# Start-up sequence of the two-layer graph kernel: input load order, the store of the first batch's normalised rows in pieces, placement of the Vector engine's wait on the zero-row store, and removal of a semaphore

A Trainium2 kernel in raw Bass, reviewed for correctness before it was run.

## The reference

~~~python
import numpy as np
import jax
import jax.numpy as jnp
def _softmax(x, axis=-1):
    return jax.nn.softmax(x, axis=axis)
def _gelu(x):
    return jax.nn.gelu(x, approximate=True)
def _silu(x):
    return jax.nn.silu(x)
def _sigmoid(x):
    return jax.nn.sigmoid(x)
def _layernorm(x, axis=-1, eps=1e-5):
    m = jnp.mean(x, axis=axis, keepdims=True)
    v = jnp.var(x, axis=axis, keepdims=True)
    return (x - m) / jnp.sqrt(v + eps)
def _scatter_add(tgt, idx, src, axis=0):
    return tgt.at[idx].add(src)
def _segment_sum(src, seg, n):
    return jax.ops.segment_sum(src, seg, n)
kernel_name = 'mk_adj_preln_d2_adj_256_403b32'
def setup_inputs(seed: int = 0):
    np.random.seed(seed)
    _w = jnp.asarray
    def _rec_inputs():
        import jax
        import jax.numpy as jnp
        _gk = jax.random.key(seed)
        x = -0.0005146 + 1 * jax.random.normal(jax.random.fold_in(_gk, 1), (8, 2048, 256), jnp.float32)
        _a = jax.random.bernoulli(jax.random.fold_in(_gk, 2), 0.015625, (8, 2048, 2048))
        _a = jnp.logical_or(_a, jnp.swapaxes(_a, -1, -2))
        _a = jnp.logical_or(_a, jnp.eye(2048, dtype=bool))
        adj = _a.astype(jnp.int32)
        return x, adj
    x, adj = _rec_inputs()
    def _L0_gnn_setup():
        import jax, jax.numpy as jnp
        import numpy as np
        B, N, C, OUT, S = (4, 2048, 256, 256, 25)
        DENSITY = 0.008
        key = jax.random.key(seed)
        kA, kX, kW = jax.random.split(key, 3)
        A = jax.random.bernoulli(kA, DENSITY, (B, N, N)).astype(jnp.int32)
        X = jax.random.normal(kX, (B, N, C), dtype=jnp.float32)
        W = jax.random.normal(kW, (2 * C, OUT), dtype=jnp.float32) * np.float32(1.0 / np.sqrt(2 * C))
        b = jnp.zeros((OUT,), dtype=jnp.float32)
        return {'A': A, 'X': X, 'W': W, 'b': b}
    _L0_gnn_all = _L0_gnn_setup()
    _L0_gnn_in = {k: v for k, v in _L0_gnn_all.items() if k in ('W', 'b', )}
    del _L0_gnn_all
    def _L1_gnn_setup():
        import jax, jax.numpy as jnp
        import numpy as np
        NEG_INF = -1000000000000.0
        ALPHA = 0.2
        key = jax.random.key(seed)
        k1, k2, k3, k4, k5 = jax.random.split(key, 5)
        B, N, Cin, Cout = (8, 2048, 256, 256)
        x = jax.random.normal(k1, (B, N, Cin), dtype=jnp.float32)
        mask = jax.random.randint(k2, (B, N, N), 0, 2, dtype=jnp.int32)
        W = jax.random.normal(k3, (Cout, Cin), dtype=jnp.float32) * Cin ** (-0.5)
        a = jax.random.normal(k4, (2, Cout), dtype=jnp.float32) * Cout ** (-0.5)
        bias = jax.random.normal(k5, (Cout,), dtype=jnp.float32)
        return {'x': x, 'mask': mask, 'W': W, 'a': a, 'bias': bias}
    _L1_gnn_all = _L1_gnn_setup()
    _L1_gnn_in = {k: v for k, v in _L1_gnn_all.items() if k in ('W', 'a', 'bias', )}
    del _L1_gnn_all
    return {
        "x": x,
        "adj": adj,
        "L0_gnn_W": _L0_gnn_in["W"],
        "L0_gnn_b": _L0_gnn_in["b"],
        "L1_gnn_W": _L1_gnn_in["W"],
        "L1_gnn_a": _L1_gnn_in["a"],
        "L1_gnn_bias": _L1_gnn_in["bias"],
    }
def reference(x, adj, L0_gnn_W, L0_gnn_b, L1_gnn_W, L1_gnn_a, L1_gnn_bias):
    import jax
    import jax.numpy as jnp
    def _L0_gnn_ref(A, X, W, b):
        import jax, jax.numpy as jnp
        import numpy as np
        B, N, C, OUT, S = (4, 2048, 256, 256, 25)
        DENSITY = 0.008
        mask = A != 0
        neg_inf = jnp.float32(-jnp.inf)
        pri = -jnp.arange(N, dtype=jnp.float32)
        scores = jnp.where(mask, pri, neg_inf)
        vals, idx = jax.lax.top_k(scores, S)
        valid = vals > neg_inf
        feats = jax.vmap(lambda x, i: x[i])(X, idx)
        feats = jnp.where(valid[..., None], feats, neg_inf)
        agg = feats.max(axis=2)
        degree = mask.sum(axis=-1)
        agg = jnp.where((degree <= S)[..., None], jnp.maximum(agg, 0.0), agg)
        h = jnp.concatenate([X, agg], axis=-1)
        out = jax.nn.relu(jnp.einsum('bnf,fo->bno', h, W) + b)
        return out
    def _L1_gnn_ref(x, mask, W, a, bias):
        import jax, jax.numpy as jnp
        import numpy as np
        NEG_INF = -1000000000000.0
        ALPHA = 0.2
        hidden = jnp.einsum('bni,oi->bno', x, W)
        av = jnp.einsum('bno,ko->bnk', hidden, a)
        attn1, attn2 = (av[..., 0], av[..., 1])
        attn = attn1[:, :, None] + attn2[:, None, :]
        attn = jax.nn.leaky_relu(attn, negative_slope=ALPHA)
        attn = jnp.where(mask > 0, attn, attn + NEG_INF)
        attn = jax.nn.softmax(attn, axis=-1)
        out = jnp.einsum('bnm,bmo->bno', attn, hidden) + bias
        return out
    h = jnp.maximum(_layernorm(x, axis=-1), 0.0)
    x = x + _L0_gnn_ref(adj, h, L0_gnn_W, L0_gnn_b)
    h = jnp.maximum(_layernorm(x, axis=-1), 0.0)
    x = x + _L1_gnn_ref(h, adj, L1_gnn_W, L1_gnn_a, L1_gnn_bias)
    return x
_drawn_inputs = setup_inputs
def setup_inputs(seed=0):
    import zlib
    import numpy as np
    out = dict(_drawn_inputs(seed))
    spreads = {'L0_gnn_b': (0.0, 0.1)}
    factors = {'L1_gnn_a': 2.941}
    for name, (base, spread) in spreads.items():
        noise = np.random.default_rng([zlib.crc32(name.encode()), seed]).standard_normal(out[name].shape)
        drawn = base * np.exp(spread * noise) if base else spread * noise
        out[name] = jnp.asarray(drawn.astype(out[name].dtype))
    for name, factor in factors.items():
        out[name] = (out[name] * factor).astype(out[name].dtype)
    return out
~~~

## The kernel before

This version passed the check below.

Parts that the change does not touch are left out, as marked.

~~~python
from contextlib import ExitStack
import numpy as np
import concourse.bass as bass
from concourse import mybir
ALU = mybir.AluOpType
ACT = mybir.ActivationFunctionType
AX = mybir.AxisListType
BF16 = mybir.dt.bfloat16
F32 = mybir.dt.float32
I32 = mybir.dt.int32
P = 128
B, N, C = 8, 2048, 256
S = 25
T = 4
QR = T * P
ROWS = B * N
QUADS = ROWS // QR
QB = N // QR
NJ = N // P
LAG = QB
AHEAD = QB + 1
TRING = 2 * QB
RING = 2 * QB
GB = 8
NG = N // GB
TOP = 32
HW = C + 4
KC = C // P
EPS = 1e-5
SLOPE = 0.2
BIG = float(2 ** 40)
RISE = 1.0 - SLOPE
FAR = float(2 ** 60)
LONE = BIG - float(np.float32(RISE)) * FAR
PADKEY = -1000.0
ZERO_ROW = TRING * QR
C_ID, C_BASE, C_J, C_POW, C_PK, C_CODE = 0, P, P + NG, P + NG + GB, P + NG + 2 * GB, P + NG + 2 * GB + P // GB
C_ALL = C_CODE + 2 * QUADS
STEPS = {
    "index": (-1, QUADS - 2),
    "load_index": (0, QUADS - 3),
    "table": (0, QUADS - 1 - AHEAD),
    "table_rows": (1, QUADS - AHEAD),
    "gather": (0, QUADS - 2),
# ... lines 45 to 47 left out
LAST = QUADS - 1
KNOWN = (QB - 1) * (T // 2)
TASKS = [(LAST - 4, 0, NJ // 2), (LAST - 3, 0, KNOWN), (LAST - 2, 0, KNOWN),
         (LAST - 3, KNOWN, NJ // 2 - KNOWN), (LAST - 1, 0, NJ // 2),
         (LAST - 2, KNOWN, NJ // 2 - KNOWN), (LAST, 0, NJ // 2)]
FINISHED = [LAST - 4, LAST - 3, LAST - 1, LAST - 2, LAST]
TASK_AT = [NJ // 2 * (LAST - 4) + sum(n for _, _, n in TASKS[:k]) for k in range(len(TASKS))]
def shape_constants():
# ... lines 56 to 62 left out
    for q in range(QUADS):
        base = N * (q // QB % (TRING // QB) + 1)
        c[:, C_CODE + 2 * q] = base
        c[:, C_CODE + 2 * q + 1] = ZERO_ROW - base
# ... lines 67 to 92 left out
def two_layers(nc, x, adj, w0, b0, w1, a1, bias1, consts, out, table, xmid, nmask):
    rows = lambda ap: ap.rearrange("b n c -> (b n) c")
    x_r, adj_r, out_r = rows(x), rows(adj), rows(out)
    quad = lambda ap, q: ap[bass.ds(q * QR, QR), :].rearrange("(t p) c -> p t c", p=P)
    tile = lambda ap, q, t: ap[bass.ds(q * QR + t * P, P), :]
    with ExitStack() as ctx:
        def sb(name, shape, dt):
            return ctx.enter_context(nc.sbuf_tensor(name, shape, dt))
        def psum(name, shape, dt):
            return ctx.enter_context(nc.psum_tensor(name, shape, dt))
        def sem(name):
            return ctx.enter_context(nc.semaphore(name))
# ... lines 105 to 123 left out
        nm_q = sb("nm_q", [P, T, N], BF16)
        adj_i = sb("adj_i", [P, 2, N], I32)
        nm_t = sb("nm_t", [P, 2, N], BF16)
        nm_x = sb("nm_x", [P, 2, N // 2], BF16)
# ... lines 128 to 166 left out
        rden = sb("rden", [P, T], F32)
        amax_q = sb("amax_q", [P, QB, T], F32)
        nmax_p = sb("nmax_p", [P, 2, T], F32)
        sum_p = sb("sum_p", [P, 2, T], F32)
# ... lines 171 to 180 left out
        x_first = near[:, 0, 0:NJ, :]
        h_first = near[:, 1, 0:NJ, :]
        near_b = near[:, :, :, :].rearrange("p a k c -> p (a k c)").bitcast(BF16)[:, 0:2 * T * N]
        nm_near = near_b.rearrange("p (t n) -> p t n", n=N)
        nm_adj = adj_i[:, :, :].rearrange("p a n -> p (a n)").bitcast(BF16).rearrange("p (t n) -> p t n", n=N)
        nm_of = {LAST - 4: nm_q[:, :, :], LAST - 3: nm_adj, LAST - 2: nm_q[:, :, :],
                 LAST - 1: nm_near[:, 0:T, :], LAST: nm_near[:, T:2 * T, :]}
        nm_x_f = nm_x[:, :, :].rearrange("p a n -> p (a n)").bitcast(F32)
        key_f = key[:, :, :].rearrange("p u g -> p (u g)")
        key2_b = key2[:, :, :].rearrange("p u g -> p (u g)").bitcast(BF16)
        a1_rows = [a1_b[:, :], nm_x_f[:, 0:QR], key_f[:, 0:QR]]
        diag_last = nm_x_f[:, QR:2 * QR]
        m_rows = [m_r[:, :], nm_t[0:3, 1, 0:QR], key2_b[0:3, 0:QR]]
        junk_last = nm_t[:, 0, :]
        part = {LAST - 3: x_ln, LAST - 2: h_ln}
        a2_of = lambda a: a2_all[:, a % RING // QB * N:(a % RING // QB + 1) * N]
        diag = lin[:, 0, :].rearrange("p (t c) -> p t c", t=T)
        w1_n = wgt_flat[:, 0:KC * C].rearrange("p (k c) -> p k c", k=KC)
        bias_row = wgt_flat[0:1, KC * C:KC * C + C]
        a_rows = wgt_flat[0:2, KC * C + C:KC * C + 2 * C]
        cat_t = h2_t[:, 0, :]
        zeros = agg[0:1, :]
        cst_in, w_in = sem("cst_in"), sem("w_in")
        first_in = [sem(f"first_in{i}") for i in range(QB)]
        first_out = sem("first_out")
        xln_in, h_in, x_in, x1_in = sem("xln_in"), sem("h_in"), sem("x_in"), sem("x1_in")
        adj_in = [sem("adj_in0"), sem("adj_in1")]
        nm_in = sem("nm_in")
        near_in = [sem("near_in0"), sem("near_in1")]
        zero_out, table_out, x1_out, out_out = sem("zero_out"), sem("table_out"), sem("x1_out"), sem("out_out")
        fill_out = sem("fill_out")
        nm_out = [sem("nm_out0"), sem("nm_out1")]
        set_done = sem("set_done")
        set_act = sem("set_act")
        set_pe = sem("set_pe")
        b1_full, b1_free = sem("b1_full"), sem("b1_free")
        b2_full, b2_free = sem("b2_full"), sem("b2_free")
        ix_step = sem("ix_step")
        idx_ready = sem("idx_ready")
        nm_made = sem("nm_made")
        nmx_made = sem("nmx_made")
        packed = sem("packed")
        agg_made = sem("agg_made")
        x1_made = sem("x1_made")
        ln_step = sem("ln_step")
        ln1_ready, ln2_ready = sem("ln1_ready"), sem("ln2_ready")
        h_made = sem("h_made")
        first_ready, first_made = sem("first_ready"), sem("first_made")
        h2_made = sem("h2_made")
        proj_pe = sem("proj_pe")
        h2t_made = sem("h2t_made")
        hid_made = sem("hid_made")
        a2_made = sem("a2_made")
        as_step = sem("as_step")
        diag_made, m_made = sem("diag_made"), sem("m_made")
        as_act = sem("as_act")
        pen_made = sem("pen_made")
        lin_made = sem("lin_made")
        arg_made = sem("arg_made")
        wgt_made = sem("wgt_made")
        wgt_used = sem("wgt_used")
        af_step = sem("af_step")
        nm_adj_in, nm_near_in = sem("nm_adj_in"), sem("nm_near_in")
        acc_read = sem("acc_read")
        cols_made = sem("cols_made")
        dist_made = sem("dist_made")
        scale_made = sem("scale_made")
        out_made = sem("out_made")
        block = ctx.enter_context(nc.Block())
        def schedule(engine, step):
            edges = sorted({s for first, last in STEPS.values() for s in (max(first, 0), last + 1)})
            for lo, hi in zip(edges, edges[1:]):
                stages = {kind for kind, (first, last) in STEPS.items() if first <= lo <= last}
                if hi - lo == 1:
                    step(lo, lo, stages)
                else:
                    with engine.Fori(lo, hi) as s:
                        step(s, lo, stages)
        @block.sync
        def _(sp):
            sp.dma_start(cst[:, :], consts).then_inc(cst_in, 16)
            batch0 = lambda ap: ap[0:N, :].rearrange("(t p) c -> p t c", p=P)
            sp.dma_start(adj_i[:, 0, :], tile(adj_r, 0, 0)).then_inc(adj_in[0], 16)
            sp.dma_start(adj_i[:, 1, :], tile(adj_r, 0, 1)).then_inc(adj_in[1], 16)
            for i in range(QB):
                sp.dma_start(x_first[:, i * T:(i + 1) * T, :], quad(x_r, i)).then_inc(first_in[i], 16)
            sp.dma_start(x_ln[:, :, :], quad(x_r, QB)).then_inc(xln_in, 16)
            sp.wait_ge(set_done, 1)
            sp.dma_start(table[ZERO_ROW:ZERO_ROW + 1, :], zeros).then_inc(zero_out, 16)
            sp.dma_start(w1_n, w1.rearrange("(k p) i -> p k i", p=P)).then_inc(w_in, 16)
            sp.dma_start(a_rows, a1).then_inc(w_in, 16)
            sp.dma_start(bias_row, bias1.rearrange("(a d) -> a d", a=1)).then_inc(w_in, 16)
            sp.dma_start(b0_row[:, :], b0.rearrange("(a d) -> a d", a=1)).then_inc(w_in, 16)
            sp.dma_start(w0_sb[:, :, :], w0.rearrange("(k p) o -> p k o", p=P)).then_inc(w_in, 16)
            sp.dma_start(table[N:2 * N, :], x_r[0:N, :]).then_inc(fill_out, 16)
            def store_table(q):
                sp.wait_ge(h_made, T * (q - QB) + T)
                sp.nop(nofuse=True)
                sp.dma_start(quad(table, q % TRING), h_ln[:, :, :]).then_inc(table_out, 16)
            def load_x_ln(q):
                sp.wait_ge(table_out, 16 * (q - QB))
                sp.nop(nofuse=True)
                sp.dma_start(x_ln[:, :, :], quad(x_r, q)).then_inc(xln_in, 16)
            def load_adj(q, t):
                if not (isinstance(q, int) and q == 0 and t < 2):
                    sp.wait_ge(nm_made, T * q + t - 1)
                    sp.nop(nofuse=True)
                sp.dma_start(adj_i[:, t % 2, :], tile(adj_r, q, t)).then_inc(adj_in[t % 2], 16)
            load_adj(0, 2)
            load_adj(0, 3)
            sp.wait_ge(first_made, NJ)
            sp.dma_start(batch0(table), h_first).then_inc(first_out, 16)
            load_adj(1, 0)
            load_adj(1, 1)
            sp.wait_ge(first_out, 16)
            sp.wait_ge(fill_out, 16)
            store_table(QB)
            sp.wait_ge(nm_out[0], 32)
            sp.wait_ge(nm_out[1], 32)
            sp.dma_start(nm_q[:, :, :], quad(nmask, 0)).then_inc(nm_in, 16)
            def step(s, lo, stages):
                a = s - LAG
                if "gather" in stages:
                    if lo > 0:
                        sp.wait_ge(x1_made, T * s)
                        sp.nop(nofuse=True)
                    sp.dma_start(h_q[:, :, :], quad(table, s % TRING)).then_inc(h_in, 16)
                    sp.dma_start(x_q[:, :, :], quad(x_r, s)).then_inc(x_in, 16)
                if "attend" in stages:
                    sp.dma_start(o_q[:, :, :], quad(xmid, a)).then_inc(x1_in, 16)
                if "index" in stages:
                    load_adj(s + 1, 2)
                    load_adj(s + 1, 3)
                if "table_rows" in stages:
                    store_table(s - 1 + AHEAD)
                if "table" in stages:
                    load_x_ln(s + AHEAD)
                if "load_index" in stages:
                    load_adj(s + 2, 0)
                    load_adj(s + 2, 1)
                if "attend" in stages:
                    sp.wait_ge(pen_made, NJ * (a + 1))
                    sp.nop(nofuse=True)
                    for u in range(2):
                        sp.wait_ge(nm_out[u], 16 * 2 * (a + 2))
                        sp.nop(nofuse=True)
                    sp.dma_start(nm_q[:, :, :], quad(nmask, a + 1)).then_inc(nm_in, 16)
                if "attend" in stages:
                    sp.wait_ge(out_made, a + 2)
                    sp.nop(nofuse=True)
                    sp.dma_start(quad(out_r, a), o_q[:, :, :]).then_inc(out_out, 16)
                if "gather" in stages:
                    sp.wait_ge(x1_made, T * s + T)
                    sp.nop(nofuse=True)
                    sp.dma_start(quad(xmid, s), x1_q[:, :, :]).then_inc(x1_out, 16)
                if "attend" in stages:
                    sp.wait_ge(out_out, 16 * (a + 1))
                    sp.nop(nofuse=True)
                if "gather" in stages:
                    sp.wait_ge(x1_out, 16 * (s + 1))
                    sp.nop(nofuse=True)
            schedule(sp, step)
            def attended(a):
                n = LAST - 4 + FINISHED.index(a)
                sp.wait_ge(out_made, n + 2)
                sp.dma_start(quad(out_r, a), o_q[:, :, :]).then_inc(out_out, 16)
                sp.wait_ge(out_out, 16 * (n + 1))
            sp.wait_ge(x1_made, T * LAST)
            sp.dma_start(h_q[:, :, :], quad(table, LAST % TRING)).then_inc(h_in, 16)
            sp.dma_start(x_q[:, :, :], quad(x_r, LAST)).then_inc(x_in, 16)
            sp.dma_start(o_q[:, :, :], quad(xmid, LAST - 4)).then_inc(x1_in, 16)
            sp.wait_ge(nm_made, T * QUADS)
            for u in range(2):
                sp.wait_ge(nm_out[u], 16 * 2 * QUADS)
            sp.dma_start(nm_adj, quad(nmask, LAST - 3)).then_inc(nm_adj_in, 16)
            sp.wait_ge(pen_made, NJ * (LAST - 3))
            sp.dma_start(nm_q[:, :, :], quad(nmask, LAST - 2)).then_inc(nm_in, 16)
            attended(LAST - 4)
            sp.wait_ge(agg_made, T * QUADS + 2)
            sp.dma_start(nm_near, nmask[(LAST - 1) * QR:QUADS * QR, :].rearrange("(t p) n -> p t n", p=P)
                         ).then_inc(nm_near_in, 16)
            sp.wait_ge(x1_made, T * QUADS)
            sp.dma_start(quad(xmid, LAST), x1_q[:, :, :]).then_inc(x1_out, 16)
            sp.wait_ge(x1_out, 16 * QUADS)
            for a in FINISHED[1:]:
                sp.dma_start(o_q[:, :, :], quad(xmid, a)).then_inc(x1_in, 16)
                attended(a)
            sp.wait_ge(zero_out, 16)
            sp.wait_ge(table_out, 16 * (QUADS - QB))
            sp.wait_ge(nm_out[0], 16 * 2 * QUADS)
            sp.wait_ge(nm_out[1], 16 * 2 * QUADS)
            sp.wait_ge(x1_out, 16 * QUADS)
            sp.wait_ge(out_out, 16 * QUADS)
        @block.gpsimd
        def _(pool):
            pool.wait_ge(zero_out, 16)
            pool.wait_ge(first_out, 16)
            pool.wait_ge(fill_out, 16)
            def step(s, lo, stages):
                if "gather" not in stages:
                    return
                if lo > 0:
                    pool.wait_ge(table_out, 16 * s if "table_rows" in stages else 16 * (QUADS - QB))
                for t in range(T):
                    if t % 2 == 0:
                        pool.wait_ge(idx_ready, 2 * s + t // 2 + 1)
                    pool.wait_ge(agg_made, T * s + t + 1)
                    pool.nop(nofuse=True)
                    for k in range(S):
                        pool.indirect_dma_start(
                            out=near[:, t % 2, k, :], out_offset=None, in_=table,
                            in_offset=bass.IndirectOffsetOnAxis(ap=idx[:, t, k:k + 1], axis=0),
                        ).then_inc(near_in[t % 2], 16)
            schedule(pool, step)
            step(LAST, LAST, {"gather"})
        @block.scalar
        def _(act):
            b1 = bank1_uses()
            act.wait_ge(cst_in, 16)
            nc.scalar.activation(ident_b[:, :], ident, ACT.Copy)
            nc.scalar.activation(neg_ident[:, :], ident, ACT.Copy, scale=-1.0)
            nc.scalar.activation(pack_w[:, :], cst[:, C_PK:C_PK + P // GB], ACT.Copy).then_inc(set_act, 1)
            def setup_weights():
                act.wait_ge(set_pe, 1)
                nc.scalar.activation(w1_t[:, :, 0:C], bank1[:, :].rearrange("p (k c) -> p k c", k=KC),
                                     ACT.Copy).then_inc(set_act, 1)
                act.wait_ge(set_pe, 2)
                nc.scalar.activation(a_t[:, :, :], bank1[:, 0:2 * KC].rearrange("p (k c) -> p k c", k=KC),
                                     ACT.Copy).then_inc(set_act, 1)
                act.wait_ge(set_pe, 3)
                nc.scalar.activation(w1_t[:, :, C:C + 2], bank1[:, 0:2 * KC].rearrange("p (k c) -> p k c", k=KC),
                                     ACT.Copy).then_inc(set_act, 1)
                act.wait_ge(set_pe, 4)
                nc.scalar.activation(bias_b[:, :], bank1[:, 0:C], ACT.Copy)
                act.wait_ge(set_act, 4)
                act.wait_ge(set_done, 2)
                for k in range(KC):
                    ins = nc.scalar.activation(wa2_b[:, k, :], ones_f[:, :], ACT.Copy,
                                               scale=w1_t[:, k, C + 1:C + 2])
                ins.then_inc(set_act, 1)
            def index_masks(q, pair, first):
                for u in range(2):
                    t = 2 * pair + u
                    act.wait_ge(adj_in[u], 16 * (2 * q + pair + 1))
                    if not (first and pair == 0):
                        act.wait_ge(nm_out[u], 16 * (2 * q + pair))
                    nc.scalar.activation(nm_t[:, u, :], adj_i[:, u, :], ACT.Relu, bias=BIG_B, scale=-BIG
                                         ).then_inc(nm_made, 1)
                for u in range(2):
                    t = 2 * pair + u
                    act.wait_ge(nm_made, T * q + t + 1)
                    act.dma_start(tile(nmask, q, t), nm_t[:, u, :]).then_inc(nm_out[u], 16)
            def index_half(q, pair, half, first):
                h = 4 * pair + half
# ... lines 435 to 440 left out
            def normalise(q, first_col, src, dst, ready, made):
                act.wait_ge(ready, q + 1)
                for t in range(T):
                    c = first_col + t
                    nc.scalar.activation(dst[:, t, :], src[:, t, :], ACT.Relu, bias=shift[:, c:c + 1],
                                         scale=rstd[:, c:c + 1]).then_inc(made, 1)
            def project(q, normalised=h2_q, between=lambda: None):
                normalise(q, T, x1_q, normalised, ln2_ready, h2_made)
                act.wait_ge(proj_pe, 2 * q + 1)
# ... lines 450 to 488 left out
            def last_quad():
# ... lines 490 to 495 left out
                for k in range(len(TASKS)):
# ... lines 497 to 517 left out
                    if k == 1:
                        project(LAST, x_q, lambda: task_setup(2))
                        act.wait_ge(b1_free, b1.n + 1)
                        act.sem_inc(a2_made, 1)
# ... lines 522 to 526 left out
            def step(s, lo, stages):
# ... lines 528 to 543 left out
                if "attend" in stages:
                    act.wait_ge(b1_free, b1.n + 1)
                    act.wait_ge(out_made, a + 1)
                    nc.scalar.activation(a2_row, a2_all[:, bass.ds((a % RING) // QB * N, N)], ACT.Copy
                                         ).then_inc(a2_made, 1)
                if "project" in stages:
                    hidden(s - 1)
                if "table_rows" in stages:
                    normalise(s, 0, x_ln, h_ln, ln1_ready, h_made)
                gathered()
                if "index" in stages:
                    index_masks(s + 1, 1, False)
                if "attend" in stages:
                    row_scores(a1_b[:, :])
                    row_maxima(m_r[:, :])
                    act.wait_ge(b1_free, b1.n + 1)
                    leaky(NJ // 2 * a, 0, a1_b[:, :])
                gathered()
                for c in range(4):
                    attended(c, c)
                gathered()
                for c in range(4, 8):
                    attended(c)
                gathered()
            act.sem_inc(b1_free, 1)
            act.wait_ge(set_done, 3)
            BIG_B = big_c[:, :]
            b1.start(-1, -1)
            index_masks(0, 0, True)
            for half in range(4):
                index_half(0, 0, half, True)
            act.wait_ge(first_ready, 1)
            for t in range(NJ):
                nc.scalar.activation(h_first[:, t, :], x_first[:, t, :], ACT.Relu, bias=shift[:, t:t + 1],
                                     scale=rstd[:, t:t + 1]).then_inc(first_made, 1)
            index_masks(0, 1, True)
            for half in range(4):
                index_half(0, 1, half, True)
            normalise(0, 0, x_ln, h_ln, ln1_ready, h_made)
            setup_weights()
            schedule(act, step)
            b1.start(LAST, LAST)
            last_quad()
        @block.vector
        def _(dve):
            b2 = bank2_uses()
            nc.vector.memset(agg[:, :], 0.0).then_inc(set_done, 1)
            nc.vector.memset(ones_f[:, :], 1.0).then_inc(set_done, 1)
            nc.vector.memset(big_c[:, :], BIG).then_inc(set_done, 1)
            nc.vector.memset(ones_b[:, :], 1.0)
            nc.vector.memset(hid[:, :, 0:1], 1.0)
            dve.wait_ge(cst_in, 16)
            nc.vector.tensor_copy(pow_i[:, :], cst[:, C_POW:C_POW + GB]).then_inc(set_done, 1)
            dve.wait_ge(set_done, 4)
            dve.sem_inc(agg_made, 2)
            dve.sem_inc(b2_free, 1)
            dve.sem_inc(arg_made, 2)
            dve.sem_inc(out_made, 1)
            dve.wait_ge(zero_out, 16)
            def statistics(cols, sources, ready, arrived=lambda c: None):
                lo, hi = cols
                chain, cnt = ln_step, Count()
                for c, src in sources:
                    arrived(c)
                    ins = nc.vector.bn_stats(stat[:, c, :], src)
                ins.then_inc(chain, 1)
                dve.wait_ge(chain, cnt.next())
                for c, _ in sources:
                    ins = nc.vector.bn_aggr(mv[:, c, :], stat[:, c, :])
                ins.then_inc(chain, 1)
                dve.wait_ge(chain, cnt.next())
                v, y, n = var[:, lo:hi], rstd[:, lo:hi], nwt[:, lo:hi]
                nc.vector.tensor_scalar(v, mv[:, lo:hi, 1], EPS, None, ALU.add).then_inc(chain, 1)
                dve.wait_ge(chain, cnt.next())
                nc.vector.tensor_scalar(rsq_i[:, lo:hi], v.bitcast(I32), 1, None, ALU.arith_shift_right
                                        ).then_inc(chain, 1)
                dve.wait_ge(chain, cnt.next())
                nc.vector.tensor_scalar(y.bitcast(I32), rsq_i[:, lo:hi], -1.0, float(0x5F3759DF), ALU.mult, ALU.add
                                        ).then_inc(chain, 1)
                dve.wait_ge(chain, cnt.next())
                for _ in range(3):
                    nc.vector.tensor_tensor(n, y, y, ALU.mult).then_inc(chain, 1)
                    dve.wait_ge(chain, cnt.next())
                    nc.vector.scalar_tensor_tensor(n, n, -0.5, v, ALU.mult, ALU.mult).then_inc(chain, 1)
                    dve.wait_ge(chain, cnt.next())
                    nc.vector.scalar_tensor_tensor(y, n, 1.5, y, ALU.add, ALU.mult).then_inc(chain, 1)
                    dve.wait_ge(chain, cnt.next())
                nc.vector.scalar_tensor_tensor(shift[:, lo:hi], mv[:, lo:hi, 0], -1.0, y, ALU.mult, ALU.mult
                                               ).then_inc(ready, 1)
                dve.sem_clear(chain)
            def table_alone():
                dve.wait_ge(xln_in, 16)
                dve.wait_ge(first_made, NJ)
                statistics((0, T), [(t, x_ln[:, t, :]) for t in range(T)], ln1_ready)
            def statistics_of_step(s, stages):
                dve.wait_ge(x1_made, T * s + T)
                if "table" in stages:
                    dve.wait_ge(xln_in, 16 * (s + 2))
                    cols, src = (0, 2 * T), [(t, x_ln[:, t, :]) for t in range(T)]
                else:
                    cols, src = (T, 2 * T), []
                src = src + [(T + t, x1_q[:, t, :]) for t in range(T)]
                statistics(cols, src, ln2_ready)
                if "table" in stages:
                    dve.wait_ge(ln2_ready, s + 1)
                    dve.sem_inc(ln1_ready, 1)
            def top_rounds(src, ix_n):
                for r in range(TOP // 8):
                    seen = []
# ... lines 653 to 729 left out
            def column_scores(a, lo=0, hi=NJ):
                batch = (a % RING) // QB
                scores = hid[:, bass.ds(batch * NJ + lo, hi - lo), C + 2]
                nc.vector.tensor_scalar(a2_slope[:, lo:hi], scores, SLOPE, None, ALU.mult)
                return nc.vector.tensor_scalar(a2_rise[:, lo:hi], scores, RISE, None, ALU.mult)
            def attend_setup(a, lo):
# ... lines 736 to 741 left out
                column_scores(a)
                row_setup(a, diag, as_n, lambda: None)
            def row_setup(a, diagonals, as_n, between, amax=amax[:, :], nmax=nmax[:, :]):
                nc.vector.tensor_copy(a1_c[:, :], hid[:, bass.ds((a % RING) * T, T), C + 1]).then_inc(as_step, 1)
# ... lines 746 to 841 left out
            def last_quad():
# ... lines 843 to 850 left out
                def largest_all(a, as_n):
# ... lines 852 to 854 left out
                    dve.wait_ge(as_step, as_n.next())
                def setup(k, as_n, between=lambda: None, nmax=nmax[:, :]):
                    a = TASKS[k][0]
                    row_setup(a, diagonals, as_n, between, amax_q[:, a - first, :], nmax)
# ... lines 859 to 869 left out
                dve.wait_ge(packed, 2 * T * QUADS)
                dve.wait_ge(table_out, 16 * (QUADS - QB))
                as_n = Count()
                dve.wait_ge(nm_in, 16 * (LAST - 3))
                dve.wait_ge(hid_made, LAST - 3)
                largest(a2_of(LAST - 4), nm_of[LAST - 4], junk_last, range(T), as_n)
                column_scores(LAST - 4)
                row_setup(LAST - 4, diagonals, as_n, lambda: None)
                maximum(LAST, 0)
                def meanwhile():
# ... lines 880 to 891 left out
                task(0, 3)
                setup(1, as_n, lambda: task(0, 4), nmax_p[:, 0, :])
                task(0, 5, 6)
                maximum(LAST, 2)
# ... lines 896 to 919 left out
                column_scores(first, 2 * KNOWN, NJ)
                setup(3, as_n, lambda: task(2, 2))
                distance(0)
                task(2, 3)
# ... lines 924 to 938 left out
                task(4, 2)
                setup(5, as_n, lambda: task(4, 3))
                distance(1)
                as_n = Count()
# ... lines 943 to 956 left out
            def step(s, lo, stages):
                b2.start(s, lo)
                a = s - LAG
                def attended(*chunks):
                    if "attend" in stages:
                        for c in chunks:
                            chunk(a, c)
                def gathered(t):
                    if "gather" in stages:
                        maximum(s, t)
                def finished(t):
                    if "gather" in stages:
                        residual0(s, t, lo)
                if "index" in stages:
                    index_words(s + 1)
                gathered(0)
                if "attend" in stages:
                    attend_setup(a, lo)
                finished(0)
                gathered(1)
                attended(0)
                if "index" in stages:
                    def between():
                        finished(1)
                        attended(1)
                    index_rest(s + 1, 0, between)
                else:
                    finished(1)
                    attended(1)
                attended(2, 3)
                gathered(2)
                if "index" in stages:
                    index_words(s + 1)
                attended(4)
                finished(2)
                attended(5, 6, 7)
                gathered(3)
                if "attend" in stages:
                    attend_end(a, near_out)
                finished(3)
                if "gather" in stages:
                    statistics_of_step(s, stages)
                if "index" in stages and lo < LAST - 1:
                    index_rest(s + 1, 1, lambda: None)
            near_out = wgt_flat[:, 0:T * C].rearrange("p (t c) -> p t c", t=T)
            b2.start(-1, -1)
            statistics((0, NJ), [(t, x_first[:, t, :]) for t in range(NJ)], first_ready,
                       lambda c: dve.wait_ge(first_in[c // T], 16))
            index_words(0)
            index_rest(0, 0, lambda: None)
            table_alone()
            index_words(0)
            index_rest(0, 1, lambda: None)
            schedule(dve, step)
            b2.start(LAST, LAST)
            last_quad()
        @block.tensor
        def _(pe):
            b1, b2 = bank1_uses(), bank2_uses()
            def setup_weights():
                pe.wait_ge(w_in, 80)
                pe.wait_ge(cst_in, 16)
                for o in range(KC):
                    for i in range(KC):
                        mm = nc.tensor.transpose(bank1[:, i * C + o * P:i * C + (o + 1) * P],
                                                 w1_n[:, o, i * P:(i + 1) * P], ident)
                mm.then_inc(set_pe, 1)
                pe.wait_ge(set_act, 2)
                for o in range(KC):
                    mm = nc.tensor.transpose(bank1[:, 2 * o:2 * o + 2], a_rows[:, o * P:(o + 1) * P], ident[0:2, 0:2])
                mm.then_inc(set_pe, 1)
                pe.wait_ge(set_act, 3)
                for i in range(KC):
                    for o in range(KC):
                        mm = nc.tensor.matmul(bank1[:, 2 * i:2 * i + 2], w1_n[:, o, i * P:(i + 1) * P], a_t[:, o, :],
                                              start=(o == 0), stop=(o == KC - 1))
                mm.then_inc(set_pe, 1)
                pe.wait_ge(set_act, 4)
                pe.wait_ge(set_done, 2)
                nc.tensor.matmul(bank1[:, 0:C], ones_f[0:1, :], bias_row, start=True, stop=True
                                 ).then_inc(set_pe, 1)
                pe.wait_ge(set_act, 5)
                pe.wait_ge(set_done, 4)
                pe.sem_inc(wgt_used, 2)
            def index_transpose(q, pair, half):
                u = half // 2
                pe.wait_ge(nm_made, T * q + 2 * pair + u + 1)
                pe.wait_ge(b1_free, b1.next())
                for i in range(NJ // 2):
                    j = half % 2 * NJ // 2 + i
                    mm = nc.tensor.transpose(bank1_b[:, i * P:(i + 1) * P], nm_t[:, u, j * P:(j + 1) * P],
                                             ident_b[:, :])
                mm.then_inc(b1_full, 1)
            def index_pack(q, pair, half):
                u = half // 2
                if half == 0:
                    pe.wait_ge(b2_free, b2.next())
                pe.wait_ge(nmx_made, 2 * T * q + 4 * pair + half + 1)
                for i in range(NJ // 2):
                    j = half % 2 * NJ // 2 + i
                    w = P // GB
                    mm = nc.tensor.matmul(bank2[:, u * NG + j * w:u * NG + (j + 1) * w],
                                          nm_x[:, half % 2, i * P:(i + 1) * P], pack_w[:, :],
                                          start=True, stop=True)
# ... lines 1061 to 1070 left out
            def layer0(s, t):
# ... lines 1072 to 1086 left out
                nc.tensor.matmul(bank2[:, 0:C], ones_f[0:1, :], b0_row[:, :], start=False, stop=True
                                 ).then_inc(b2_full, 1)
            def project(q, normalised=h2_q, before=lambda: None, after=lambda: None):
                pe.wait_ge(h2_made, T * q + T)
                for k in range(KC):
# ... lines 1092 to 1129 left out
            def products(a, c, first, last):
                batch = (a % RING) // QB
                for i in range(2):
                    j = 2 * c + i
# ... lines 1134 to 1152 left out
            def last_quad():
# ... lines 1154 to 1164 left out
                for k in range(len(TASKS)):
# ... lines 1166 to 1192 left out
                    if k == 1:
                        pe.wait_ge(acc_read, 2)
                        project(LAST, x_q, lambda: task_setup(2), lambda: task_starts(2))
            def step(s, lo, stages):
                b1.start(s, lo)
# ... lines 1198 to 1235 left out
_INS = ["x", "adj", "L0_gnn_W", "L0_gnn_b", "L1_gnn_W", "L1_gnn_a", "L1_gnn_bias"]
def kernel(**inputs):
# ... lines 1238 to 1242 left out
    for name, a in laid_out:
        arrays[f"in_{name}_dram"] = a
        args.append(nc.dram_tensor(f"in_{name}_dram", a.shape, mybir.dt.from_np(a.dtype), kind="ExternalInput").ap())
    out = nc.dram_tensor("out_0_dram", (B, N, C), F32, kind="ExternalOutput").ap()
    table = nc.dram_tensor("table_dram", (ZERO_ROW + 1, C), F32, kind="Internal").ap()
    xmid = nc.dram_tensor("xmid_dram", (ROWS, C), F32, kind="Internal").ap()
    nmask = nc.dram_tensor("nmask_dram", (ROWS, N), BF16, kind="Internal").ap()
    two_layers(nc, *args, out, table, xmid, nmask)
    r = _run(nc, [arrays], core_ids=[0])
    return r.results[0]["out_0_dram"]
~~~

## The change

The change shortens the start-up. The first x quad is loaded ahead of the adjacency tiles, so the layer-norm statistics can start earlier. The first batch's normalised rows go to `table` in four quad-sized stores, each issued once its four tiles are made. The Vector engine no longer waits for the zero-row store before the statistics and first index work, but only before the main schedule. The semaphore `as_act` is dropped.

~~~diff
--- before.py
+++ after.py
@@ -232,9 +232,8 @@
         hid_made = sem("hid_made")
         a2_made = sem("a2_made")
         as_step = sem("as_step")
         diag_made, m_made = sem("diag_made"), sem("m_made")
-        as_act = sem("as_act")
         pen_made = sem("pen_made")
         lin_made = sem("lin_made")
         arg_made = sem("arg_made")
         wgt_made = sem("wgt_made")
@@ -258,13 +257,12 @@
                         step(s, lo, stages)
         @block.sync
         def _(sp):
             sp.dma_start(cst[:, :], consts).then_inc(cst_in, 16)
-            batch0 = lambda ap: ap[0:N, :].rearrange("(t p) c -> p t c", p=P)
-            sp.dma_start(adj_i[:, 0, :], tile(adj_r, 0, 0)).then_inc(adj_in[0], 16)
-            sp.dma_start(adj_i[:, 1, :], tile(adj_r, 0, 1)).then_inc(adj_in[1], 16)
             for i in range(QB):
                 sp.dma_start(x_first[:, i * T:(i + 1) * T, :], quad(x_r, i)).then_inc(first_in[i], 16)
+                if i < 2:
+                    sp.dma_start(adj_i[:, i, :], tile(adj_r, 0, i)).then_inc(adj_in[i], 16)
             sp.dma_start(x_ln[:, :, :], quad(x_r, QB)).then_inc(xln_in, 16)
             sp.wait_ge(set_done, 1)
             sp.dma_start(table[ZERO_ROW:ZERO_ROW + 1, :], zeros).then_inc(zero_out, 16)
             sp.dma_start(w1_n, w1.rearrange("(k p) i -> p k i", p=P)).then_inc(w_in, 16)
@@ -287,13 +285,14 @@
                     sp.nop(nofuse=True)
                 sp.dma_start(adj_i[:, t % 2, :], tile(adj_r, q, t)).then_inc(adj_in[t % 2], 16)
             load_adj(0, 2)
             load_adj(0, 3)
-            sp.wait_ge(first_made, NJ)
-            sp.dma_start(batch0(table), h_first).then_inc(first_out, 16)
+            for i in range(QB):
+                sp.wait_ge(first_made, (i + 1) * T)
+                sp.dma_start(quad(table, i), h_first[:, i * T:(i + 1) * T, :]).then_inc(first_out, 16)
             load_adj(1, 0)
             load_adj(1, 1)
-            sp.wait_ge(first_out, 16)
+            sp.wait_ge(first_out, 16 * QB)
             sp.wait_ge(fill_out, 16)
             store_table(QB)
             sp.wait_ge(nm_out[0], 32)
             sp.wait_ge(nm_out[1], 32)
@@ -373,9 +372,9 @@
             sp.wait_ge(out_out, 16 * QUADS)
         @block.gpsimd
         def _(pool):
             pool.wait_ge(zero_out, 16)
-            pool.wait_ge(first_out, 16)
+            pool.wait_ge(first_out, 16 * QB)
             pool.wait_ge(fill_out, 16)
             def step(s, lo, stages):
                 if "gather" not in stages:
                     return
@@ -598,9 +597,8 @@
             dve.sem_inc(agg_made, 2)
             dve.sem_inc(b2_free, 1)
             dve.sem_inc(arg_made, 2)
             dve.sem_inc(out_made, 1)
-            dve.wait_ge(zero_out, 16)
             def statistics(cols, sources, ready, arrived=lambda c: None):
                 lo, hi = cols
                 chain, cnt = ln_step, Count()
                 for c, src in sources:
@@ -1006,8 +1004,9 @@
             index_rest(0, 0, lambda: None)
             table_alone()
             index_words(0)
             index_rest(0, 1, lambda: None)
+            dve.wait_ge(zero_out, 16)
             schedule(dve, step)
             b2.start(LAST, LAST)
             last_quad()
         @block.tensor
~~~

## The check

The check is the build for the chip, then a run in the instruction-level simulator with its race detector on. The run must end, and the outputs must be finite and agree with the reference within bounds. The ways it can end:

A. it passes
B. a data race: two accesses to the same memory (SBUF, PSUM or DRAM) that nothing orders, a PSUM bank conflict among them
C. a semaphore race: a wait that different increments can meet, or an increment or clear that is not ordered with a wait and can change what the wait sees
D. deadlock or hang: instructions wait on each other for ever, whether the build finds the cycle, the simulator stops, or the run times out
E. NaN or inf turns up in an output or on the way
F. wrong values: finite, but they differ from the reference by more than the check allows
G. a read of memory that was never written or still holds another tile's data, or an access out of bounds
H. the build refuses the kernel: no space, an operand or instruction that the hardware rules do not allow, or a check of the builder such as low-precision accumulation
I. the chip stops the program with an error

## The review, before the run

**Zero row against `agg` (least trust).** `zeros = agg[0:1, :]` is the source of the DMA into `table[ZERO_ROW]`. `dve.wait_ge(zero_out, 16)` is what keeps the Vector engine from overwriting `agg` during that read. The wait now stands after `statistics`, `index_words`, `index_rest` and `table_alone`, so none of these may write `agg`.
- `statistics` is shown whole. It writes `stat`, `mv`, `var`, `rsq_i`, `rstd`, `nwt` and `shift`.
- The index routines are partly hidden, but the steady loop constrains them. `gathered(1)` comes before `index_rest(s + 1, 0, between)`, and `finished(1)` is called inside `between`. `gathered(2)` comes before the second `index_words`, and `finished(2)` after it. Both routines therefore run while `agg` is live for layer 0, and using it as scratch there would already be a fault.
- The first `maximum` comes from `gathered(0)` in step 0, after the moved wait.

The zero DMA itself waits only on `set_done` reaching 1, from the first memset. The later wait therefore cannot form a cycle.

**Other users of `zero_out`.** GpSimd waits on it before any gather that may read `ZERO_ROW`, and SP waits on it at the end. The SP code ahead of the zero DMA contains no earlier completion wait on a load. The early Vector wait therefore passed on no load completion that SP had waited for.

**`first_out`.** There are now QB = 4 stores of 16 each, 64 in total. Both visible waits, SP's and GpSimd's, became `16 * QB` = 64. That value needs all four DMAs to be complete, so overlapping increments cannot satisfy it early. `w_in` already uses this pattern, with five DMAs and a wait for 80.

**`first_made`.** ScalarE adds 1 per tile, in order, 16 in total. SP waits for 4, 8, 12 and 16, then stores `h_first[:, i*T:(i+1)*T, :]`. Store i reads exactly tiles 4i to 4i+3, while ScalarE is writing only later tiles. `table_alone` still waits for NJ = 16 before it rewrites `shift` and `rstd`.

**Shapes and addresses.** `quad(table, i)` covers rows 512i to 512i+511 as [128, 4, 256], matching the source slice. The four together cover rows 0 to 2047 in the (t p) order that `batch0` gave. They are disjoint from the fill of rows 2048 to 4095 and from `ZERO_ROW` = 4096.

**Reuse of `near`.** `x_first` and `h_first` alias it. Gathers start only after `first_out` reaches 64. That implies every store has read its source and every ScalarE read of `x_first` has finished. The Vector reads of `x_first` come before `first_ready`.

**Reuse of `table`.** Later `store_table` calls and the `h_q` loads follow SP's wait for 64. `store_table(QB)` also follows `fill_out`.

**Load order.** The loop issues adjacency tile i after x quad i for i = 0 and 1, so `adj_in[0]` and `adj_in[1]` still get one initial 16 each. `load_adj(0, 2)` and `load_adj(0, 3)` wait for `nm_made` of 1 and 2, so each buffer is reloaded only after its mask is made. Every x quad keeps its own `first_in[i]`.

**Deadlock.** ScalarE makes the first two masks, does four index halves, then waits on `first_ready`. The Vector statistics need only the x loads and, through the earlier wait on `cst_in`, the constants load. The x loads and the constants load have no wait in front of them, and the first two halves of index work do not need SP's first-batch stores. SP's four waits are met by ScalarE's sixteen activations. `load_adj(1, 0)` then needs `nm_made` of 3, from `index_masks(0, 1, True)`, whose tiles were requested before the stores. No cycle appears.

**Names and numerics.** `batch0` has no remaining use in the fully shown SP block. `as_act` has no visible use besides its definition; a use in the omitted lines would be a build-time name error. No arithmetic, dtype or PSUM access changes.

Chances: A 93%, B 3%, C 1%, D 1%, E 0.3%, F 0.5%, G 0.4%, H 0.6%, I 0.2%.

Forecast: A.

## The result

The version passed the check.

## Which parts matter

Each of these was run through the same check:

- the change without its part at lines 262 to 267 (from `batch0 = lambda ap: ap[0:N, :].rearrange("(t p) c -> p t c", p=P)`) of the kernel before: passed the check
- the change without its part at lines 377 to 377 (from `pool.wait_ge(first_out, 16)`) of the kernel before: failed with a semaphore race ("SemaphoreRace: Pool (I-601) waits for semaphore $106 first_out >= 16, which can be met by SP (I-75) (incremented it to 16) and also by SP (I-81) (incremented it to 64): on hardware the wait may pass after either.")

## Why

**Four stores on one semaphore.** The old single store of batch 0 became QB = 2048 / 512 = 4 stores, each with `.then_inc(first_out, 16)`. Nothing makes SP wait between them for completion, so the four can be in flight together. The only value that proves all four have landed is 4 × 16 = 64.

Both visible waits were raised to it: `sp.wait_ge(first_out, 16 * QB)` and `pool.wait_ge(first_out, 16 * QB)`. A sum of 64 is also the total ever added, so no subset of increments can meet the wait.

The run that kept GpSimd's old wait decides this point. With `pool.wait_ge(first_out, 16)` the check reported a semaphore race in which the wait "can be met by SP (I-75) (incremented it to 16) and also by SP (I-81) (incremented it to 64)". GpSimd could then start gathering from `table` into `near`, which `h_first` aliases, while later stores still read it. Leaving SP's wait at 16 was not run. That wait stands before the first `h_q` load from `quad(table, s % TRING)`.

**Each store against ScalarE.** ScalarE adds 1 to `first_made` per tile, in order, and no other visible code adds to it. SP waits for `(i + 1) * T`, that is 4, 8, 12 and 16, before storing tiles 4i to 4i+3. ScalarE then writes only later tiles, which are other bytes. A wait of `i * T` would let the first store read four tiles not yet made (not run).

**Addresses.** `quad(table, i)` covers rows 512i to 512i + 511 in the same (t p) order as `batch0`. The four together cover rows 0 to 2047. The fill writes rows 2048 to 4095, and the zero row is TRING × QR = 8 × 512 = 4096, so no two of these writes overlap.

**The moved zero-row wait.** `dve.wait_ge(zero_out, 16)` protects `agg[0:1, :]`, the source of the zero-row DMA. It now stands just before `schedule(dve, step)`. Between the old and new places run `statistics`, two calls of `index_words` and of `index_rest`, and `table_alone`.

`statistics` visibly writes no `agg`. The index bodies are left out, but in the loop `index_rest(s + 1, 0, between)` starts after `gathered(1)` with `finished(1)` inside its `between`, and a call of `index_words` stands between `gathered(2)` and `finished(2)`, where `agg` is expected to be live. That order does not cover what `index_rest` does after its `between`. The passing run with the race detector agrees. Had one of the moved-over routines written `agg`, it could have raced with the DMA's read (not run).

**Load order.** Each x quad keeps its own `first_in[i]`, and each adjacency buffer still gets one first increment of 16. No wait stands in front of any of these loads. The run without this part also passed, so with the other edits either order passes the check.

**The removed semaphore.** The build passed, so no code that ran needs `as_act`.

**What is not settled.** No run left out the moved wait, the four-store loop or SP's raised wait. GpSimd also waits for `zero_out` before its first gather. If `maximum` waits for the gather, as its place suggests, the Vector engine's own wait may be redundant. That body is not visible, so this stays open. Nothing shown measures any gain in time.

## On a chip

The pass does not show whether issuing the first x quad ahead of the adjacency tiles brings it in sooner: the Trainium skill's page "DMA: Bandwidth & Descriptors" says that DMAs share the same 16 engines and that those of one queue may complete out of order. The same page supports the wait for the full 64, since a partial count does not tell which bytes have landed. No chip run is shown.

## The review in hindsight

The forecast was right. The deciding step was "That value needs all four DMAs to be complete, so overlapping increments cannot satisfy it early." The run with GpSimd's wait back at 16 confirms it: the tool names the increments to 16 and to 64 as both able to meet the wait.

The review gave the least trust to the zero row and used the loop's order of `gathered`, `index_rest` and `finished` to reason about hidden bodies, though that order says nothing of what `index_rest` does after its `between`. It did treat the Vector wait as the thing that protects `agg`, without weighing that GpSimd waits for `zero_out` before any gather, which may already order the first `maximum`. No run shown bears on that.

One small flaw is in the deadlock paragraph. It says ScalarE does four index halves before waiting on `first_ready`, then argues only that "the first two halves of index work do not need SP's first-batch stores". All four halves stand ahead of the sixteen activations, so the argument had to cover all four. The outcome does not change.

## What to carry to other kernels

When one DMA is split into several on the same semaphore, find every wait on that semaphore, on every engine, and check that each one that needs all the pieces asks for the full sum added up to that point. A wait left at the old value can be met by more than one increment, which the check reported here as a semaphore race. When a producer's wait is split as well, check that each piece waits for exactly the last tile it reads.
